# Paired adjacency loads over 32-partition blocks, one accumulator half per slot, and the output stage moved from the Vector engine to Scalar and GpSimd

A Trainium2 kernel in raw Bass, reviewed for correctness before it was run.

## The reference

~~~python
import numpy as np
import jax
import jax.numpy as jnp
def _softmax(x, axis=-1):
    return jax.nn.softmax(x, axis=axis)
def _gelu(x):
    return jax.nn.gelu(x, approximate=True)
def _silu(x):
    return jax.nn.silu(x)
def _sigmoid(x):
    return jax.nn.sigmoid(x)
def _layernorm(x, axis=-1, eps=1e-05):
    m = jnp.mean(x, axis=axis, keepdims=True)
    v = jnp.var(x, axis=axis, keepdims=True)
    return (x - m) / jnp.sqrt(v + eps)
def _scatter_add(tgt, idx, src, axis=0):
    return tgt.at[idx].add(src)
def _segment_sum(src, seg, n):
    return jax.ops.segment_sum(src, seg, n)
kernel_name = 'mk_adj_preln_d1_adj_r2_a017d9'
def setup_inputs(seed: int=0):
    np.random.seed(seed)
    _w = jnp.asarray
    def _rec_inputs():
        import jax
        import jax.numpy as jnp
        _gk = jax.random.key(seed)
        x = -0.0002928 + 1 * jax.random.normal(jax.random.fold_in(_gk, 1), (8192, 256), jnp.float32)
        _w = (1.0 + jnp.arange(8192, dtype=jnp.float32)) ** (-0.5)
        _w = _w / _w.mean()
        _pij = jnp.clip(0.000244141 * _w[:, None] * _w[None, :], 0.0, 1.0)
        _a = jax.random.uniform(jax.random.fold_in(_gk, 2), (8192, 8192)) < _pij
        _a = jnp.logical_or(_a, jnp.eye(8192, dtype=bool))
        _af = _a.astype(jnp.float32)
        _af = _af * jax.random.uniform(jax.random.fold_in(_gk, 3), (8192, 8192), jnp.float32, 0.05, 1)
        adj = _af
        return (x, adj)
    x, adj = _rec_inputs()
    def _L0_gnn_setup():
        import jax, jax.numpy as jnp
        import numpy as np
        EPS = 1e-08
        key = jax.random.key(seed)
        k1, k2, k3, k4 = jax.random.split(key, 4)
        N, IN, OUT = (4096, 256, 256)
        x = jax.random.normal(k1, (N, IN), dtype=jnp.float32)
        adj = jax.random.uniform(k2, (N, N), dtype=jnp.float32)
        W = jax.random.normal(k3, (OUT, IN), dtype=jnp.float32) * (1.0 / np.sqrt(IN))
        b = jax.random.normal(k4, (OUT,), dtype=jnp.float32) * 0.01
        return {'x': x, 'adj': adj, 'W': W, 'b': b}
    _L0_gnn_all = _L0_gnn_setup()
    _L0_gnn_in = {k: v for k, v in _L0_gnn_all.items() if k in ('W', 'b')}
    del _L0_gnn_all
    return {'x': x, 'adj': adj, 'L0_gnn_W': _L0_gnn_in['W'], 'L0_gnn_b': _L0_gnn_in['b']}
def reference(x, adj, L0_gnn_W, L0_gnn_b):
    import jax
    import jax.numpy as jnp
    def _L0_gnn_ref(x, adj, W, b):
        import jax, jax.numpy as jnp
        import numpy as np
        EPS = 1e-08
        deg = adj.sum(axis=1)
        dis = (deg + EPS) ** (-0.5)
        a_norm = dis[:, None] * adj * dis[None, :]
        h = a_norm @ x
        return h @ W.T + b
    h = jnp.maximum(_layernorm(x, axis=-1), 0.0)
    x = x + _L0_gnn_ref(h, adj, L0_gnn_W, L0_gnn_b)
    return x
_drawn_inputs = setup_inputs
def setup_inputs(seed=0):
    import zlib
    import numpy as np
    out = dict(_drawn_inputs(seed))
    spreads = {}
    factors = {'L0_gnn_b': 7.393}
    for name, (base, spread) in spreads.items():
        noise = np.random.default_rng([zlib.crc32(name.encode()), seed]).standard_normal(out[name].shape)
        drawn = base * np.exp(spread * noise) if base else spread * noise
        out[name] = jnp.asarray(drawn.astype(out[name].dtype))
    for name, factor in factors.items():
        out[name] = (out[name] * factor).astype(out[name].dtype)
    return out
~~~

## The kernel before

This version passed the check below.

~~~python
from contextlib import ExitStack
import concourse.bass as bass
from concourse import mybir
F32 = mybir.dt.float32
F32R = mybir.dt.float32r
ALU = mybir.AluOpType
ACT = mybir.ActivationFunctionType
AX_X = mybir.AxisListType.X
LN_EPS = 1e-5
DEG_EPS = 1e-8
def gnn_block_kernel(nc, x, adj, W, b, out, part_dram):
    N, FD = x.shape
    T = 128
    B = 32
    Q = T // B
    S = 4
    UC = 1024
    RUN = UC // Q
    M = UC // T
    NC = N // UC
    HC = 2
    G = S * HC
    NQ = N // (S * T)
    QP = NQ // NC
    FH = FD // T
    ACT_SUMS = 3
    assert QP == 2 and FH == 2 and NC == 8 and M == HC * 4
    L_UNITS = QP * NC * (NC - 1) // 2
    UNITS = L_UNITS + QP * NC * (NC + 1) // 2
    L_TURNS = NQ - QP
    FIRST_M = NC
    D_UNITS = NC + QP * NC * (NC - 1) // 2
    def counted(eng, name, start):
        reg = eng.alloc_register(name)
        eng.reg_mov(reg, start)
        return reg
    adj_rows = adj.rearrange("(r p) c -> p r c", p=T)
    adj_blocks = adj.rearrange("(r b i) (c a l) -> r c a i b l", b=Q, i=B, a=Q, l=RUN)
    x_rows = x.rearrange("(r p) f -> p r f", p=T)
    x_cols = x.rearrange("(c a m j) f -> c a j m f", a=Q, m=M, j=B)
    out_rows = out.rearrange("(r p) f -> p r f", p=T)
    with ExitStack() as ctx:
        def sb(name, shape, dt=F32):
            return ctx.enter_context(nc.sbuf_tensor(name, shape, dt))
        def pb(name, shape):
            return ctx.enter_context(nc.psum_tensor(name, shape, F32))
        def sem(name):
            return ctx.enter_context(nc.semaphore(name))
        hs = sb("hs", [T, NC * M, 2 * FD], F32R)
        mt = sb("mt", [T, S, UC])
        dt_ = sb("dt_", [T, S, UC])
        tt = sb("tt", [T, 2, UC])
        hi = sb("hi", [T, 4, 4 * T], F32R)
        lo = sb("lo", [T, 4, 4 * T], F32R)
        lsum = sb("lsum", [T, QP, S * Q * NC])
        dsum = sb("dsum", [T, QP, S * NC])
        z = sb("z", [T, QP, S * Q])
        dq = sb("dq", [T, QP, S])
        nx = sb("nx", [T, M, FD])
        part = sb("part", [T, S, FD])
        b_bc = sb("b_bc", [T, FD])
        w_sb = sb("w_sb", [T, FH, FD])
        wT = sb("wT", [T, FH, FD])
        totT = sb("totT", [T, FH, T])
        ident = sb("ident", [T, T])
        same = sb("same", [T, T])
        zeros = sb("zeros", [T, T], F32R)
        stats = sb("stats", [T, M, 6])
        mv = sb("mv", [T, M, 2])
        vare = sb("vare", [T, M])
        rstd = sb("rstd", [T, M])
        dege = sb("dege", [T, QP * S * Q])
        disq = sb("disq", [T, QP * S * Q])
        mhalf = sb("mhalf", [T, QP * S * Q])
        disx = sb("disx", [T, M])
        dis = sb("dis", [T, NQ * S])
        tot = dt_[:, 0, :].rearrange("p (s f) -> p s f", s=S)
        xb = dt_[:, 1, :].rearrange("p (s f) -> p s f", s=S)
        acc = [pb(f"acc{s}", [T, 512]) for s in range(S)]
        fin_t = pb("fin_t", [T, 512])
        fin_o = pb("fin_o", [T, 512])
        deg_ps = pb("deg_ps", [T, 512])
        m_loaded = [sem(f"m_loaded{s}") for s in range(S)]
        p0_loaded = [sem(f"p0_loaded{s}") for s in range(S)]
        d_loaded = [sem(f"d_loaded{s}") for s in range(S)]
        tt_ready = sem("tt_ready")
        hi_ready = sem("hi_ready")
        lo_ready = sem("lo_ready")
        pieces_used = sem("pieces_used")
        m_summed = sem("m_summed")
        m_summed_dve = sem("m_summed_dve")
        p0_summed = sem("p0_summed")
        d_summed = sem("d_summed")
        quad_summed = sem("quad_summed")
        dsum_clear = sem("dsum_clear")
        z_ready = sem("z_ready")
        spread_ready = sem("spread_ready")
        dege_ready = sem("dege_ready")
        disq_ready = sem("disq_ready")
        disx_ready = sem("disx_ready")
        dis_ready = sem("dis_ready")
        nx_loaded = sem("nx_loaded")
        stats_done = sem("stats_done")
        mv_done = sem("mv_done")
        vare_ready = sem("vare_ready")
        rstd_ready = sem("rstd_ready")
        nx_scaled = sem("nx_scaled")
        nx_ready = sem("nx_ready")
        hs_hi = sem("hs_hi")
        hs_ready = sem("hs_ready")
        half_read = sem("half_read")
        acc_read = sem("acc_read")
        part_stored = sem("part_stored")
        zero_stored = sem("zero_stored")
        tot_loaded = sem("tot_loaded")
        tot_used = sem("tot_used")
        totT_ready = sem("totT_ready")
        fin_ready = sem("fin_ready")
        xb_loaded = sem("xb_loaded")
        xb_ready = sem("xb_ready")
        o_ready = sem("o_ready")
        o_stored = sem("o_stored")
        w_loaded = sem("w_loaded")
        b_loaded = sem("b_loaded")
        wT_psum = sem("wT_psum")
        wT_ready = sem("wT_ready")
        ident_ready = sem("ident_ready")
        same_ready = sem("same_ready")
        fills_ready = sem("fills_ready")
        SAME_STEPS = 2 * Q
        FILLS = 5
        block = ctx.enter_context(nc.Block())
        @block.sync
        def _(sp):
            def load_p0(R, c, t, s):
                if t > 0:
                    sp.wait_ge(p0_summed, (t - 1) * S + s + 1)
                sp.dma_start(mt[:, s, :], adj_rows[:, R * S + s, c * UC:(c + 1) * UC]).then_inc(p0_loaded[s], 16)
            def load_m(R, c, u1, s, summed=True):
                src = adj_blocks[bass.ds(R * S + s, 1), bass.ds(c, 1)].rearrange("r c a i b l -> (r c a) i b l")
                sp.compute_val(src.offset * 4)
                if u1 is None:
                    sp.wait_ge(p0_summed, (FIRST_M - 1) * S + s + 1)
                else:
                    turned = sp.compute_val(u1 * S + (s + 1))
                    sums = sp.compute_val(u1 * ACT_SUMS + (s + 1))
                    sums_dve = sp.compute_val(u1 + 1)
                    sp.wait_ge(tt_ready, turned)
                    if summed and s < ACT_SUMS:
                        sp.wait_ge(m_summed, sums)
                    elif summed:
                        sp.wait_ge(m_summed_dve, sums_dve)
                for b_ in range(Q):
                    sp.dma_start(mt[:, s, b_ * RUN:(b_ + 1) * RUN], src[:, :, b_, :]).then_inc(m_loaded[s], 16)
            def load_d(R, c, d1, s):
                src = adj_rows[:, bass.ds(R * S + s, 1), bass.ds(c * UC, UC)]
                sp.compute_val(src.offset * 4)
                if d1 is not None:
                    sp.wait_ge(d_summed, d1 * S + (s + 1))
                sp.dma_start(dt_[:, s:s + 1, :], src).then_inc(d_loaded[s], 16)
            def both(R, i, u1, d1):
                for s in range(S):
                    load_m(R, i, u1, s)
                    load_d(R, NC - 1 - i, d1, s)
            u_reg = counted(sp, "sp_u", 0)
            d_reg = counted(sp, "sp_d", NC - 1)
            def loop_both(R, first, end):
                with sp.Fori(first, end) as i:
                    both(R, i, sp.snap(u_reg), sp.snap(d_reg))
                    sp.reg_add(u_reg, u_reg, 1)
                    sp.reg_add(d_reg, d_reg, 1)
            def loop_only_d(R, first, end):
                with sp.Fori(first, end) as i:
                    for s in range(S):
                        load_d(R, NC - 1 - i, sp.snap(d_reg), s)
                    sp.reg_add(d_reg, d_reg, 1)
            def loop_only_m(R, first, end, summed=True):
                with sp.Fori(first, end) as c:
                    for s in range(S):
                        load_m(R, c, sp.snap(u_reg), s, summed)
                    sp.reg_add(u_reg, u_reg, 1)
            for R in range(QP):
                for i in range(NC // 2):
                    t = R * (NC // 2) + i
                    for s in range(S):
                        load_d(R, NC - 1 - i, t - 1 if t > 0 else None, s)
                        load_p0(R, i, t, s)
            both(QP, 0, None, NC - 1)
            sp.reg_add(d_reg, d_reg, 1)
            loop_only_d(QP, 1, NC - 1)
            loop_both(QP + 1, 0, 1)
            loop_only_d(QP + 1, 1, NC - 1)
            with sp.Fori(2, NC // 2) as P:
                with sp.Fori(0, QP) as h:
                    loop_both(P * QP + h, 0, P)
                    loop_only_d(P * QP + h, P, NC - P)
            with sp.Fori(0, QP) as h:
                loop_both(NC // 2 * QP + h, 0, NC // 2)
            with sp.Fori(NC // 2 + 1, NC) as P:
                with sp.Fori(0, QP) as h:
                    loop_both(P * QP + h, 0, NC - P)
                    loop_only_m(P * QP + h, NC - P, P)
            for s in range(S):
                load_m(0, 0, L_UNITS - 1, s)
            sp.reg_mov(u_reg, L_UNITS)
            loop_only_m(0, 1, NC, summed=False)
            loop_only_m(1, 0, NC, summed=False)
            with sp.Fori(1, NC) as P:
                with sp.Fori(0, QP) as h:
                    loop_only_m(P * QP + h, P, NC, summed=False)
        @block.tensor
        def _(pe):
            def products(u, c, k):
                s, half = k // HC, k % HC
                pe.wait_ge(lo_ready, u * G + (k + 1))
                for j in range(4):
                    tile = c * M + (half * 4 + j)
                    pe.matmul(acc[s][:, :], hi[:, k % 4, j * T:(j + 1) * T], hs[:, bass.ds(tile, 1), :],
                              start=False, stop=True, skip_group_check=True)
                    last = pe.matmul(acc[s][:, 0:FD], lo[:, k % 4, j * T:(j + 1) * T], hs[:, bass.ds(tile, 1), 0:FD],
                                     start=False, stop=True, skip_group_check=True)
                last.then_inc(pieces_used, 1)
            def clear(turn, s):
                if not (isinstance(turn, int) and turn == 0):
                    pe.wait_ge(acc_read, (turn - 1) * S + (s + 1))
                pe.matmul(acc[s][:, 0:2], zeros[:, :], zeros[:, 0:2], start=True, stop=True, skip_group_check=True)
            def spread(P):
                pe.wait_ge(z_ready, (P + 1) * (QP * Q))
                pe.matmul(deg_ps[:, 0:QP * S * Q], same[:, :], z[:, :, :], start=True, stop=True
                          ).then_inc(spread_ready, 1)
            def turn_total(n, s):
                pe.wait_ge(acc_read, (n + L_TURNS) * S + (s + 1))
                for f in range(FH):
                    last = pe.transpose(fin_t[:, f * T:(f + 1) * T], tot[:, s, f * T:(f + 1) * T], ident[:, :])
                last.then_inc(tot_used, 1)
            def times_w(n, s):
                pe.wait_ge(totT_ready, n * S + (s + 1))
                if not (isinstance(n, int) and n == 0 and s == 0):
                    pe.wait_ge(o_ready, n * S + s)
                for f in range(FH):
                    last = pe.matmul(fin_o[:, 0:FD], totT[:, f, :], wT[:, f, :], start=(f == 0), stop=(f == FH - 1))
                last.then_inc(fin_ready, 1)
            def unit(u, c, turn=None, finish=None, spreads=None, new_h=False):
                if new_h:
                    pe.wait_ge(hs_ready, (c + 1) * M)
                for k in range(G):
                    if turn is not None and k % HC == 0:
                        clear(turn, k // HC)
                    products(u, c, k)
                    if spreads is not None and k == 0:
                        spread(spreads)
                    if finish is not None:
                        if 2 <= k <= 5:
                            times_w(finish, k - 2)
                        if 1 <= k <= 4:
                            turn_total(finish, k - 1)
            pe.wait_ge(ident_ready, 2)
            pe.wait_ge(same_ready, SAME_STEPS)
            pe.wait_ge(fills_ready, FILLS)
            pe.wait_ge(w_loaded, 16)
            for f in range(FH):
                for o in range(FH):
                    last = pe.transpose(fin_t[:, (f * FH + o) * T:(f * FH + o + 1) * T],
                                        w_sb[:, o, f * T:(f + 1) * T], ident[:, :])
            last.then_inc(wT_psum, 1)
            pe.wait_ge(wT_ready, 1)
            spread(0)
            for h in range(QP):
                unit(h, 0, turn=h, new_h=True)
            u_reg = counted(pe, "pe_u", QP)
            def next_unit(c, **kw):
                unit(pe.snap(u_reg), c, **kw)
                pe.reg_add(u_reg, u_reg, 1)
            def loop_units(first, end, new_h=False):
                with pe.Fori(first, end) as c:
                    next_unit(c, new_h=new_h)
            with pe.Fori(2, NC) as P:
                for h in range(QP):
                    next_unit(0, turn=P * QP + (h - QP), spreads=P - 1 if h == 0 else None)
                    loop_units(1, P, new_h=True)
            unit(L_UNITS, 0, turn=L_TURNS, spreads=NC - 1)
            pe.reg_mov(u_reg, L_UNITS + 1)
            loop_units(1, NC, new_h=True)
            next_unit(0, turn=L_TURNS + 1, finish=0)
            loop_units(1, NC)
            with pe.Fori(1, NC - 1) as P:
                for h in range(QP):
                    next_unit(P, turn=P * QP + (h + L_TURNS), finish=P * QP + (h - 1))
                    loop_units(P + 1, NC)
            for h in range(QP):
                R = NQ - QP + h
                unit(UNITS - QP + h, NC - 1, turn=L_TURNS + R, finish=R - 1)
            for s in range(S):
                turn_total(NQ - 1, s)
                times_w(NQ - 1, s)
        @block.scalar
        def _(act):
            def upper(u, k):
                g = u * G + k
                s, half = k // HC, k % HC
                if half == 0:
                    act.wait_ge(tt_ready, u * S + (s + 1))
                if not (isinstance(u, int) and u == 0 and k < 4):
                    act.wait_ge(pieces_used, g - 3)
                nc.scalar.activation(hi[:, k % 4, :], tt[:, s % 2, half * 4 * T:(half + 1) * 4 * T], ACT.Copy
                                     ).then_inc(hi_ready, 1)
            def sum_m(h, c, s):
                for b_ in range(Q):
                    at = bass.ds((s * Q + b_) * NC + c, 1)
                    last = nc.scalar.activation(mt[:, s, b_ * RUN:(b_ + 1) * RUN], mt[:, s, b_ * RUN:(b_ + 1) * RUN], ACT.Copy,
                                                accum_out=lsum[:, h, at])
                last.then_inc(m_summed, 1)
            def sum_d(h, i, d, s):
                act.wait_ge(d_loaded[s], (d + 1) * 16)
                at = bass.ds(s * NC + (NC - 1) - i, 1)
                nc.scalar.activation(dt_[:, s, :], dt_[:, s, :], ACT.Copy, accum_out=dsum[:, h, at]
                                     ).then_inc(d_summed, 1)
            def relu(P):
                act.wait_ge(nx_scaled, (P + 1) * M)
                nc.scalar.activation(nx[:, :, :], nx[:, :, :], ACT.Relu).then_inc(nx_ready, 1)
            def hs_upper(P, m):
                if m == 0:
                    act.wait_ge(disx_ready, (P + 1) * Q)
                    act.wait_ge(nx_ready, P + 1)
                nc.scalar.activation(hs[:, bass.ds(P * M + m, 1), 0:FD], nx[:, m:m + 1, :], ACT.Copy,
                                     scale=disx[:, m:m + 1]).then_inc(hs_hi, 1)
            def copy_total(n, s):
                act.wait_ge(tot_used, n * S + (s + 1))
                if not (isinstance(n, int) and n == 0 and s == 0):
                    act.wait_ge(fin_ready, n * S + s)
                nc.scalar.activation(totT[:, :, :], fin_t[:, 0:FD], ACT.Copy).then_inc(totT_ready, 1)
            HS_AFTER = {4: (0, 1, 2), 5: (3, 4, 5), 6: (6, 7)}
            def unit(u, h=None, c=None, i=None, d=None, finish=None, builds=None, norms=None):
                for k in range(G):
                    upper(u, k)
                    if builds is not None:
                        for m in HS_AFTER.get(k, ()):
                            hs_upper(builds, m)
                    if finish is not None and 3 <= k <= 6:
                        copy_total(finish, k - 3)
                    if k % HC == HC - 1:
                        s = k // HC
                        if c is not None and s < ACT_SUMS:
                            sum_m(h, c, s)
                        if d is not None:
                            sum_d(h, i, d, s)
                if norms is not None:
                    relu(norms)
            u_reg = counted(act, "act_u", QP)
            d_reg = counted(act, "act_d", NC)
            def next_both(h, i, u=None, **kw):
                unit(act.snap(u_reg) if u is None else u, h=h, c=i, i=i, d=act.snap(d_reg), **kw)
                if u is None:
                    act.reg_add(u_reg, u_reg, 1)
                act.reg_add(d_reg, d_reg, 1)
            def loop_both(h, first, end):
                with act.Fori(first, end) as i:
                    next_both(h, i)
            def loop_only_d(h, first, end):
                with act.Fori(first, end) as i:
                    for s in range(S):
                        sum_d(h, i, act.snap(d_reg), s)
                    act.reg_add(d_reg, d_reg, 1)
            def loop_only_m(first, end, h=None):
                with act.Fori(first, end) as c:
                    unit(act.snap(u_reg), h=h, c=c if h is not None else None)
                    act.reg_add(u_reg, u_reg, 1)
            def sums_free(R):
                act.wait_ge(dsum_clear, R - 1)
            act.wait_ge(fills_ready, FILLS)
            for h in range(QP):
                for i in range(NC // 2):
                    for s in range(S):
                        sum_d(h, i, h * (NC // 2) + i, s)
                if h == 0:
                    relu(0)
                    act.wait_ge(wT_psum, 1)
                    nc.scalar.activation(wT[:, :, :], fin_t[:, :], ACT.Copy).then_inc(wT_ready, 1)
            for m in range(M):
                hs_upper(0, m)
            for h in range(QP):
                sums_free(QP + h)
                next_both(h, 0, u=h, norms=1 if h == 1 else None)
                loop_only_d(h, 1, NC - 1)
            with act.Fori(2, NC // 2) as P:
                for h in range(QP):
                    sums_free(P * QP + h)
                    next_both(h, 0, builds=P - 1 if h == 0 else None, norms=P if h == 1 else None)
                    loop_both(h, 1, P)
                    loop_only_d(h, P, NC - P)
            P = NC // 2
            for h in range(QP):
                sums_free(P * QP + h)
                next_both(h, 0, builds=P - 1 if h == 0 else None, norms=P if h == 1 else None)
                loop_both(h, 1, P)
            with act.Fori(NC // 2 + 1, NC - 1) as P:
                for h in range(QP):
                    sums_free(P * QP + h)
                    next_both(h, 0, builds=P - 1 if h == 0 else None, norms=P if h == 1 else None)
                    loop_both(h, 1, NC - P)
                    loop_only_m(NC - P, P, h)
            P = NC - 1
            for h in range(QP):
                sums_free(P * QP + h)
                next_both(h, 0, builds=P - 1 if h == 0 else None, norms=P if h == 1 else None)
                loop_only_m(1, P, h)
            unit(L_UNITS, builds=NC - 1)
            act.reg_mov(u_reg, L_UNITS + 1)
            def next_unit(**kw):
                unit(act.snap(u_reg), **kw)
                act.reg_add(u_reg, u_reg, 1)
            loop_only_m(1, NC)
            next_unit(finish=0)
            loop_only_m(1, NC)
            with act.Fori(1, NC - 1) as P:
                for h in range(QP):
                    next_unit(finish=P * QP + (h - 1))
                    loop_only_m(P + 1, NC)
            for h in range(QP):
                unit(UNITS - QP + h, finish=NQ - QP + h - 1)
            for s in range(S):
                copy_total(NQ - 1, s)
        @block.vector
        def _(dve):
            def turn_slot(u, s):
                dve.wait_ge(m_loaded[s], (u + 1) * (16 * Q))
                nc.vector.transpose(tt[:, s % 2, :].rearrange("p (m b i) -> p b m i", m=M, b=Q),
                                    mt[:, s, :].rearrange("p (b m j) -> p b m j", b=Q, m=M)).then_inc(tt_ready, 1)
            def lower(u, k):
                s, half = k // HC, k % HC
                dve.wait_ge(hi_ready, u * G + (k + 1))
                nc.vector.tensor_tensor(lo[:, k % 4, :], tt[:, s % 2, half * 4 * T:(half + 1) * 4 * T],
                                        hi[:, k % 4, :].bitcast(F32), ALU.subtract).then_inc(lo_ready, 1)
            def sum_m(h, c, s):
                nc.vector.tensor_reduce(
                    lsum[:, h, :].rearrange("p (s c) -> p s c", c=NC)[:, s * Q:(s + 1) * Q, bass.ds(c, 1)],
                    mt[:, s, :].rearrange("p (b l) -> p b l", b=Q), AX_X, ALU.add).then_inc(m_summed_dve, 1)
            def read_acc(turn, u, s, dst, other):
                dve.wait_ge(pieces_used, u * G + HC * (s + 1))
                if other is None:
                    step = nc.vector.tensor_copy(dst, acc[s][:, FD:2 * FD])
                else:
                    step = nc.vector.tensor_tensor(dst, acc[s][:, FD:2 * FD], other, ALU.add)
                step.then_inc(half_read, 1)
                dve.wait_ge(half_read, turn * S + (s + 1))
                nc.vector.tensor_tensor(dst, acc[s][:, 0:FD], dst, ALU.add).then_inc(acc_read, 1)
            def spill(turn, u, s):
                if not (isinstance(turn, int) and turn == 0):
                    dve.wait_ge(part_stored, turn * 16)
                read_acc(turn, u, s, part[:, s, :], None)
            def full(n, u, s):
                dve.wait_ge(tot_loaded, (n + 1) * 16)
                read_acc(n + L_TURNS, u, s, tot[:, s, :], tot[:, s, :])
            def output(n, s):
                dve.wait_ge(fin_ready, n * S + (s + 1))
                dve.wait_ge(xb_ready, n + 1)
                nc.vector.scalar_tensor_tensor(out=xb[:, s, :], in0=fin_o[:, 0:FD],
                                               scalar=dis[:, bass.ds(n * S + s, 1)], in1=xb[:, s, :],
                                               op0=ALU.mult, op1=ALU.add).then_inc(o_ready, 1)
            def quad_sums(R, h, u, d):
                dve.wait_ge(d_summed, d * S)
                if u is not None:
                    dve.wait_ge(m_summed, u * ACT_SUMS)
                    dve.wait_ge(m_summed_dve, u)
                nc.vector.tensor_reduce(z[:, h, :], lsum[:, h, :].rearrange("p (s c) -> p s c", c=NC),
                                        AX_X, ALU.add).then_inc(quad_summed, 1)
                nc.vector.tensor_reduce(dq[:, h, :], dsum[:, h, :].rearrange("p (s c) -> p s c", c=NC),
                                        AX_X, ALU.add).then_inc(quad_summed, 1)
                dve.wait_ge(quad_summed, (R + 1) * 2)
                for b_ in range(Q):
                    p = slice(b_ * B, (b_ + 1) * B)
                    zb = z[p, h, :].rearrange("p (s b) -> p s b", b=Q)[:, :, b_]
                    nc.vector.tensor_tensor(zb, zb, dq[p, h, :], ALU.add).then_inc(z_ready, 1)
                nc.vector.memset(dsum[:, h, :], 0.0).then_inc(dsum_clear, 1)
            def x_stats(P, ms):
                for m in ms:
                    if m == 0:
                        dve.wait_ge(nx_loaded, (P + 1) * (16 * Q))
                    nc.vector.bn_stats(stats[:, m, :], nx[:, m, :]).then_inc(stats_done, 1)
            def x_aggr(P):
                for m in range(M):
                    nc.vector.bn_aggr(mv[:, m, :], stats[:, m, :]).then_inc(mv_done, 1)
            def x_var(P):
                dve.wait_ge(mv_done, (P + 1) * M)
                nc.vector.tensor_scalar(vare[:, :], mv[:, :, 1], LN_EPS, None, ALU.add).then_inc(vare_ready, 1)
            def x_scale(P, ms):
                for m in ms:
                    if m == 0:
                        dve.wait_ge(rstd_ready, P + 1)
                    nc.vector.tensor_scalar(nx[:, m, :], nx[:, m, :], mv[:, m, 0:1], rstd[:, m:m + 1],
                                            ALU.subtract, ALU.mult).then_inc(nx_scaled, 1)
            def deg_eps(P):
                dve.wait_ge(spread_ready, P + 1)
                nc.vector.tensor_scalar(dege[:, :], deg_ps[:, 0:QP * S * Q], DEG_EPS, None, ALU.add
                                        ).then_inc(dege_ready, 1)
            def place_dis(P):
                dve.wait_ge(disq_ready, P + 1)
                for a in range(Q):
                    p = slice(a * B, (a + 1) * B)
                    nc.vector.tensor_copy(disx[p, :], disq[p, a * M:(a + 1) * M]).then_inc(disx_ready, 1)
                for b_ in range(Q):
                    p = slice(b_ * B, (b_ + 1) * B)
                    nc.vector.tensor_copy(dis[p, bass.ds(P * (QP * S), QP * S)],
                                          disq[p, :].rearrange("p (r b) -> p r b", b=Q)[:, :, b_]
                                          ).then_inc(dis_ready, 1)
            def hs_lower(P, ms):
                for m in ms:
                    dve.wait_ge(hs_hi, P * M + (m + 1))
                    tile = bass.ds(P * M + m, 1)
                    nc.vector.scalar_tensor_tensor(out=hs[:, tile, FD:2 * FD], in0=nx[:, m:m + 1, :],
                                                   scalar=disx[:, m:m + 1], in1=hs[:, tile, 0:FD].bitcast(F32),
                                                   op0=ALU.mult, op1=ALU.subtract).then_inc(hs_ready, 1)
            READ_AT = [0, 1, 2, 4]
            HS_AFTER = {5: (0, 1, 2), 6: (3, 4, 5), 7: (6, 7)}
            def unit(u, h=None, c=None, spills=None, finish=None, builds=None, norms=None, ends=False):
                for k in range(G):
                    if k in READ_AT:
                        s = READ_AT.index(k)
                        if spills is not None:
                            spill(spills, u - 1, s)
                        if finish is not None:
                            full(finish, u - 1, s)
                    if norms is not None and k == 2:
                        dve.wait_ge(stats_done, (norms + 1) * M)
                    lower(u, k)
                    if norms is not None and 5 <= k <= 6:
                        x_scale(norms, range((k - 5) * M // 2, (k - 4) * M // 2))
                    if k % HC == 0 and not (ends and k + HC == G):
                        if not (isinstance(u, int) and u == 0 and k == 0):
                            dve.wait_ge(lo_ready, u * G + k)
                        turn_slot(u, k // HC + 1) if k + HC < G else turn_slot(u + 1, 0)
                    if c is not None and k == G - 2:
                        sum_m(h, c, S - 1)
                    if norms is not None:
                        if k < 2:
                            x_stats(norms, range(k * M // 2, (k + 1) * M // 2))
                        if k == 2:
                            x_aggr(norms)
                        if k == 3:
                            x_var(norms)
                    if builds is not None:
                        if k == 2:
                            deg_eps(builds)
                        if k == 3:
                            place_dis(builds)
                        hs_lower(builds, HS_AFTER.get(k, ()))
                    if finish is not None and k >= 4:
                        output(finish, k - 4)
            u_reg = counted(dve, "dve_u", QP)
            d_reg = counted(dve, "dve_d", NC + QP * (NC - 1))
            def next_unit(**kw):
                unit(dve.snap(u_reg), **kw)
                dve.reg_add(u_reg, u_reg, 1)
            def loop_units(first, end, h=None):
                with dve.Fori(first, end) as c:
                    next_unit(h=h, c=c if h is not None else None)
            dve.wait_ge(fills_ready, FILLS)
            for h in range(QP):
                for i in range(NC // 2):
                    for s in range(S):
                        t = h * (NC // 2) + i
                        dve.wait_ge(p0_loaded[s], (t + 1) * 16)
                        nc.vector.tensor_reduce(dsum[:, h, s * NC + i:s * NC + i + 1], mt[:, s, :], AX_X, ALU.add
                                                ).then_inc(p0_summed, 1)
                if h == 0:
                    x_stats(0, range(M))
                    dve.wait_ge(stats_done, M)
                    x_aggr(0)
                    x_var(0)
                    x_scale(0, range(M))
                dve.wait_ge(p0_summed, (h + 1) * (NC // 2) * S)
                quad_sums(h, h, None, (h + 1) * (NC // 2))
            deg_eps(0)
            place_dis(0)
            hs_lower(0, range(M))
            turn_slot(0, 0)
            for h in range(QP):
                unit(h, h=h, c=0, spills=0 if h else None, norms=1 if h else None)
                quad_sums(QP + h, h, h + 1, NC + (NC - 1) * (h + 1))
            with dve.Fori(2, NC) as P:
                for h in range(QP):
                    next_unit(h=h, c=0, spills=P * QP + (h - QP - 1), builds=P - 1 if h == 0 else None,
                              norms=P if h == 1 else None)
                    loop_units(1, P, h)
                    with dve.Fori(P, NC) as i:
                        dve.reg_add(d_reg, d_reg, 1)
                    quad_sums(P * QP + h, h, dve.snap(u_reg), dve.snap(d_reg))
            unit(L_UNITS, spills=L_TURNS - 1, builds=NC - 1)
            dve.reg_mov(u_reg, L_UNITS + 1)
            loop_units(1, NC)
            dve.wait_ge(dis_ready, NC * Q)
            next_unit(finish=0)
            loop_units(1, NC)
            with dve.Fori(1, NC - 1) as P:
                for h in range(QP):
                    next_unit(finish=P * QP + (h - 1))
                    loop_units(P + 1, NC)
            for h in range(QP):
                unit(UNITS - QP + h, finish=NQ - QP + h - 1, ends=(h == QP - 1))
            for s in range(S):
                full(NQ - 1, UNITS - 1, s)
                output(NQ - 1, s)
        @block.gpsimd
        def _(pool):
            def load_nx(P):
                if not (isinstance(P, int) and P == 0):
                    pool.wait_ge(hs_ready, P * M)
                for a in range(Q):
                    pool.dma_start(nx[a * B:(a + 1) * B, :, :],
                                   x_cols[bass.ds(P, 1), a].rearrange("c j m f -> (c j) m f")
                                   ).then_inc(nx_loaded, 16)
            def power_var(P):
                pool.wait_ge(vare_ready, P + 1)
                nc.gpsimd.tensor_tensor(rstd[:, :], vare[:, :], mhalf[:, 0:M], ALU.pow).then_inc(rstd_ready, 1)
            def power_deg(P):
                pool.wait_ge(dege_ready, P + 1)
                nc.gpsimd.tensor_tensor(disq[:, :], dege[:, :], mhalf[:, :], ALU.pow).then_inc(disq_ready, 1)
            def store_part(R):
                pool.wait_ge(acc_read, (R - (QP - 1)) * S)
                pool.dma_start(part_dram[:, bass.ds(R * S, S), :], part[:, :, :]).then_inc(part_stored, 16)
            def load_last(n):
                if not (isinstance(n, int) and n == 0):
                    pool.wait_ge(tot_used, n * S)
                    pool.wait_ge(o_stored, n * 16)
                pool.dma_start(tot, part_dram[:, bass.ds(n * S, S), :]).then_inc(tot_loaded, 16)
                pool.dma_start(xb, x_rows[:, bass.ds(n * S, S), :]).then_inc(xb_loaded, 16)
                pool.wait_ge(xb_loaded, (n + 1) * 16)
                nc.gpsimd.tensor_tensor(xb, xb, b_bc[:, :].rearrange("p (s f) -> p s f", s=1).to_broadcast([T, S, FD]),
                                        ALU.add).then_inc(xb_ready, 1)
            def store_out(n):
                pool.wait_ge(o_ready, (n + 1) * S)
                if isinstance(n, int):
                    rows = n * S
                else:
                    pool.reg_add(out_reg, out_reg, S)
                    rows = pool.snap(out_reg, min_val=S, max_val=(NQ - 1) * S)
                pool.dma_start(out_rows[:, bass.ds(rows, S), :], xb).then_inc(o_stored, 16)
            load_nx(0)
            pool.dma_start(w_sb[:, :, :], W.rearrange("(q p) f -> p q f", p=T)).then_inc(w_loaded, 16)
            pool.dma_start(b_bc[:, :], b.partition_broadcast(T)).then_inc(b_loaded, 16)
            nc.gpsimd.memset(lsum[:, :, :], 0.0).then_inc(fills_ready, 1)
            nc.gpsimd.memset(dsum[:, :, :], 0.0).then_inc(fills_ready, 1)
            nc.gpsimd.memset(mhalf[:, :], -0.5).then_inc(fills_ready, 1)
            nc.gpsimd.memset(zeros[:, :].bitcast(F32), 0.0).then_inc(fills_ready, 1)
            nc.gpsimd.memset(part[:, :, :], 0.0).then_inc(fills_ready, 1)
            nc.gpsimd.memset(ident[:, :], 0.0).then_inc(ident_ready, 1)
            nc.gpsimd.memset(same[:, :], 0.0).then_inc(same_ready, 1)
            pool.wait_ge(ident_ready, 1)
            nc.gpsimd.affine_select(out=ident[:, :], in_=ident[:, :], compare_op=ALU.not_equal, fill=1.0, base=0,
                                    pattern=[[-1, T]], channel_multiplier=1).then_inc(ident_ready, 1)
            for n, off in enumerate(range(-(Q - 1), Q)):
                pool.wait_ge(same_ready, n + 1)
                nc.gpsimd.affine_select(out=same[:, :], in_=same[:, :], compare_op=ALU.not_equal, fill=1.0,
                                        base=off * B, pattern=[[-1, T]], channel_multiplier=1
                                        ).then_inc(same_ready, 1)
            pool.wait_ge(fills_ready, FILLS)
            for R in range(QP):
                pool.dma_start(part_dram[:, R * S:(R + 1) * S, :], part[:, :, :]).then_inc(zero_stored, 16)
            pool.wait_ge(zero_stored, 16 * QP)
            power_var(0)
            power_deg(0)
            load_nx(1)
            power_var(1)
            store_part(QP)
            with pool.Fori(2, NC) as P:
                power_deg(P - 1)
                store_part(P * QP - 1)
                load_nx(P)
                power_var(P)
                store_part(P * QP)
            power_deg(NC - 1)
            store_part(NQ - 1)
            pool.wait_ge(part_stored, 16 * (NQ - QP))
            pool.wait_ge(b_loaded, 16)
            pool.wait_ge(d_summed, D_UNITS * S)
            load_last(0)
            store_out(0)
            out_reg = counted(pool, "pool_out", 0)
            with pool.Fori(1, NQ) as n:
                load_last(n)
                store_out(n)
            pool.wait_ge(o_stored, 16 * NQ)
_INS = ["x", "adj", "L0_gnn_W", "L0_gnn_b"]
def kernel(**inputs):
    import numpy as _np
    import concourse.bacc as _bacc
    from concourse import mybir as _mybir
    from concourse.bass_utils import run_bass_kernel_spmd as _run
    nc = _bacc.Bacc("TRN2", target_bir_lowering=False, num_devices=1)
    arrays, args = {}, []
    for name in _INS:
        a = _np.ascontiguousarray(inputs[name])
        arrays[f"in_{name}_dram"] = a
        args.append(nc.dram_tensor(f"in_{name}_dram", a.shape, _mybir.dt.from_np(a.dtype), kind="ExternalInput").ap())
    shape = inputs["x"].shape
    out = nc.dram_tensor("out_0_dram", shape, _mybir.dt.float32, kind="ExternalOutput").ap()
    part = nc.dram_tensor("part_dram", (128, shape[0] // 128, shape[1]), _mybir.dt.float32, kind="Internal").ap()
    gnn_block_kernel(nc, *args, out, part)
    r = _run(nc, [arrays], core_ids=[0])
    return r.results[0]["out_0_dram"]
~~~

## The change

The change lightens the Vector engine and the sync queue. Adjacency blocks are fetched for two slots at a time, in four DMAs of 32 partitions each, under one semaphore per pair. All three split-precision products now accumulate into the same 256 PSUM columns, so one Vector instruction drains an accumulator where two were needed. The final row scaling moves to the Scalar engine, which writes a `res` buffer, and GpSimd adds it to `x + b` before the store.

~~~diff
--- before.py
+++ after.py
@@ -13,8 +13,9 @@
     T = 128
     B = 32
     Q = T // B
     S = 4
+    V = 2
     UC = 1024
     RUN = UC // Q
     M = UC // T
     NC = N // UC
@@ -34,9 +35,9 @@
         reg = eng.alloc_register(name)
         eng.reg_mov(reg, start)
         return reg
     adj_rows = adj.rearrange("(r p) c -> p r c", p=T)
-    adj_blocks = adj.rearrange("(r b i) (c a l) -> r c a i b l", b=Q, i=B, a=Q, l=RUN)
+    adj_blocks = adj.rearrange("(r i) (c a l) -> a i r c l", i=B, a=Q, l=RUN)
     x_rows = x.rearrange("(r p) f -> p r f", p=T)
     x_cols = x.rearrange("(c a m j) f -> c a j m f", a=Q, m=M, j=B)
     out_rows = out.rearrange("(r p) f -> p r f", p=T)
     with ExitStack() as ctx:
@@ -75,13 +76,14 @@
         disx = sb("disx", [T, M])
         dis = sb("dis", [T, NQ * S])
         tot = dt_[:, 0, :].rearrange("p (s f) -> p s f", s=S)
         xb = dt_[:, 1, :].rearrange("p (s f) -> p s f", s=S)
+        res = dt_[:, 2, :].rearrange("p (s f) -> p s f", s=S)
         acc = [pb(f"acc{s}", [T, 512]) for s in range(S)]
         fin_t = pb("fin_t", [T, 512])
         fin_o = pb("fin_o", [T, 512])
         deg_ps = pb("deg_ps", [T, 512])
-        m_loaded = [sem(f"m_loaded{s}") for s in range(S)]
+        m_loaded = [sem(f"m_loaded{v}") for v in range(S // V)]
         p0_loaded = [sem(f"p0_loaded{s}") for s in range(S)]
         d_loaded = [sem(f"d_loaded{s}") for s in range(S)]
         tt_ready = sem("tt_ready")
         hi_ready = sem("hi_ready")
@@ -107,9 +109,8 @@
         nx_scaled = sem("nx_scaled")
         nx_ready = sem("nx_ready")
         hs_hi = sem("hs_hi")
         hs_ready = sem("hs_ready")
-        half_read = sem("half_read")
         acc_read = sem("acc_read")
         part_stored = sem("part_stored")
         zero_stored = sem("zero_stored")
         tot_loaded = sem("tot_loaded")
@@ -117,8 +118,9 @@
         totT_ready = sem("totT_ready")
         fin_ready = sem("fin_ready")
         xb_loaded = sem("xb_loaded")
         xb_ready = sem("xb_ready")
+        res_ready = sem("res_ready")
         o_ready = sem("o_ready")
         o_stored = sem("o_stored")
         w_loaded = sem("w_loaded")
         b_loaded = sem("b_loaded")
@@ -135,34 +137,37 @@
             def load_p0(R, c, t, s):
                 if t > 0:
                     sp.wait_ge(p0_summed, (t - 1) * S + s + 1)
                 sp.dma_start(mt[:, s, :], adj_rows[:, R * S + s, c * UC:(c + 1) * UC]).then_inc(p0_loaded[s], 16)
-            def load_m(R, c, u1, s, summed=True):
-                src = adj_blocks[bass.ds(R * S + s, 1), bass.ds(c, 1)].rearrange("r c a i b l -> (r c a) i b l")
-                sp.compute_val(src.offset * 4)
+            def load_m(R, c, u1, v, summed=True):
+                src = [adj_blocks[a, :, bass.ds((R * S + v * V) * Q, V * Q), bass.ds(c, 1), :] for a in range(Q)]
+                for a in range(Q):
+                    sp.compute_val(src[a].offset * 4)
                 if u1 is None:
-                    sp.wait_ge(p0_summed, (FIRST_M - 1) * S + s + 1)
+                    sp.wait_ge(p0_summed, (FIRST_M - 1) * S + (v + 1) * V)
                 else:
-                    turned = sp.compute_val(u1 * S + (s + 1))
-                    sums = sp.compute_val(u1 * ACT_SUMS + (s + 1))
+                    turned = sp.compute_val(u1 * S + (v + 1) * V)
+                    sums = sp.compute_val(u1 * ACT_SUMS + min((v + 1) * V, ACT_SUMS))
                     sums_dve = sp.compute_val(u1 + 1)
                     sp.wait_ge(tt_ready, turned)
-                    if summed and s < ACT_SUMS:
+                    if summed:
                         sp.wait_ge(m_summed, sums)
-                    elif summed:
-                        sp.wait_ge(m_summed_dve, sums_dve)
-                for b_ in range(Q):
-                    sp.dma_start(mt[:, s, b_ * RUN:(b_ + 1) * RUN], src[:, :, b_, :]).then_inc(m_loaded[s], 16)
+                        if v == 1:
+                            sp.wait_ge(m_summed_dve, sums_dve)
+                for a in range(Q):
+                    sp.dma_start(mt[a * B:(a + 1) * B, v * V:(v + 1) * V, :].rearrange("i s (b l) -> i (s b) l", b=Q),
+                                 src[a].rearrange("i r c l -> i (r c) l")).then_inc(m_loaded[v], 16)
             def load_d(R, c, d1, s):
                 src = adj_rows[:, bass.ds(R * S + s, 1), bass.ds(c * UC, UC)]
                 sp.compute_val(src.offset * 4)
                 if d1 is not None:
                     sp.wait_ge(d_summed, d1 * S + (s + 1))
                 sp.dma_start(dt_[:, s:s + 1, :], src).then_inc(d_loaded[s], 16)
             def both(R, i, u1, d1):
-                for s in range(S):
-                    load_m(R, i, u1, s)
-                    load_d(R, NC - 1 - i, d1, s)
+                for v in range(S // V):
+                    load_m(R, i, u1, v)
+                    for s in range(v * V, (v + 1) * V):
+                        load_d(R, NC - 1 - i, d1, s)
             u_reg = counted(sp, "sp_u", 0)
             d_reg = counted(sp, "sp_d", NC - 1)
             def loop_both(R, first, end):
                 with sp.Fori(first, end) as i:
@@ -175,10 +180,10 @@
                         load_d(R, NC - 1 - i, sp.snap(d_reg), s)
                     sp.reg_add(d_reg, d_reg, 1)
             def loop_only_m(R, first, end, summed=True):
                 with sp.Fori(first, end) as c:
-                    for s in range(S):
-                        load_m(R, c, sp.snap(u_reg), s, summed)
+                    for v in range(S // V):
+                        load_m(R, c, sp.snap(u_reg), v, summed)
                     sp.reg_add(u_reg, u_reg, 1)
             for R in range(QP):
                 for i in range(NC // 2):
                     t = R * (NC // 2) + i
@@ -199,10 +204,10 @@
             with sp.Fori(NC // 2 + 1, NC) as P:
                 with sp.Fori(0, QP) as h:
                     loop_both(P * QP + h, 0, NC - P)
                     loop_only_m(P * QP + h, NC - P, P)
-            for s in range(S):
-                load_m(0, 0, L_UNITS - 1, s)
+            for v in range(S // V):
+                load_m(0, 0, L_UNITS - 1, v)
             sp.reg_mov(u_reg, L_UNITS)
             loop_only_m(0, 1, NC, summed=False)
             loop_only_m(1, 0, NC, summed=False)
             with sp.Fori(1, NC) as P:
@@ -214,10 +219,12 @@
                 s, half = k // HC, k % HC
                 pe.wait_ge(lo_ready, u * G + (k + 1))
                 for j in range(4):
                     tile = c * M + (half * 4 + j)
-                    pe.matmul(acc[s][:, :], hi[:, k % 4, j * T:(j + 1) * T], hs[:, bass.ds(tile, 1), :],
-                              start=False, stop=True, skip_group_check=True)
+                    for half_h in (0, 1):
+                        pe.matmul(acc[s][:, 0:FD], hi[:, k % 4, j * T:(j + 1) * T],
+                                  hs[:, bass.ds(tile, 1), half_h * FD:(half_h + 1) * FD],
+                                  start=False, stop=True, skip_group_check=True)
                     last = pe.matmul(acc[s][:, 0:FD], lo[:, k % 4, j * T:(j + 1) * T], hs[:, bass.ds(tile, 1), 0:FD],
                                      start=False, stop=True, skip_group_check=True)
                 last.then_inc(pieces_used, 1)
             def clear(turn, s):
@@ -234,10 +241,8 @@
                     last = pe.transpose(fin_t[:, f * T:(f + 1) * T], tot[:, s, f * T:(f + 1) * T], ident[:, :])
                 last.then_inc(tot_used, 1)
             def times_w(n, s):
                 pe.wait_ge(totT_ready, n * S + (s + 1))
-                if not (isinstance(n, int) and n == 0 and s == 0):
-                    pe.wait_ge(o_ready, n * S + s)
                 for f in range(FH):
                     last = pe.matmul(fin_o[:, 0:FD], totT[:, f, :], wT[:, f, :], start=(f == 0), stop=(f == FH - 1))
                 last.then_inc(fin_ready, 1)
             def unit(u, c, turn=None, finish=None, spreads=None, new_h=False):
@@ -325,20 +330,26 @@
                 nc.scalar.activation(hs[:, bass.ds(P * M + m, 1), 0:FD], nx[:, m:m + 1, :], ACT.Copy,
                                      scale=disx[:, m:m + 1]).then_inc(hs_hi, 1)
             def copy_total(n, s):
                 act.wait_ge(tot_used, n * S + (s + 1))
-                if not (isinstance(n, int) and n == 0 and s == 0):
-                    act.wait_ge(fin_ready, n * S + s)
                 nc.scalar.activation(totT[:, :, :], fin_t[:, 0:FD], ACT.Copy).then_inc(totT_ready, 1)
+            def scale_rows(n, s):
+                act.wait_ge(fin_ready, n * S + (s + 1))
+                nc.scalar.activation(res[:, s, :], fin_o[:, 0:FD], ACT.Copy, scale=dis[:, bass.ds(n * S + s, 1)]
+                                     ).then_inc(res_ready, 1)
             HS_AFTER = {4: (0, 1, 2), 5: (3, 4, 5), 6: (6, 7)}
             def unit(u, h=None, c=None, i=None, d=None, finish=None, builds=None, norms=None):
                 for k in range(G):
                     upper(u, k)
                     if builds is not None:
                         for m in HS_AFTER.get(k, ()):
                             hs_upper(builds, m)
                     if finish is not None and 3 <= k <= 6:
+                        if k > 3:
+                            scale_rows(finish, k - 4)
                         copy_total(finish, k - 3)
+                    if finish is not None and k == 7:
+                        scale_rows(finish, S - 1)
                     if k % HC == HC - 1:
                         s = k // HC
                         if c is not None and s < ACT_SUMS:
                             sum_m(h, c, s)
@@ -419,12 +430,14 @@
             for h in range(QP):
                 unit(UNITS - QP + h, finish=NQ - QP + h - 1)
             for s in range(S):
                 copy_total(NQ - 1, s)
+                scale_rows(NQ - 1, s)
         @block.vector
         def _(dve):
             def turn_slot(u, s):
-                dve.wait_ge(m_loaded[s], (u + 1) * (16 * Q))
+                if s % V == 0:
+                    dve.wait_ge(m_loaded[s // V], (u + 1) * (16 * Q))
                 nc.vector.transpose(tt[:, s % 2, :].rearrange("p (m b i) -> p b m i", m=M, b=Q),
                                     mt[:, s, :].rearrange("p (b m j) -> p b m j", b=Q, m=M)).then_inc(tt_ready, 1)
             def lower(u, k):
                 s, half = k // HC, k % HC
@@ -437,27 +450,18 @@
                     mt[:, s, :].rearrange("p (b l) -> p b l", b=Q), AX_X, ALU.add).then_inc(m_summed_dve, 1)
             def read_acc(turn, u, s, dst, other):
                 dve.wait_ge(pieces_used, u * G + HC * (s + 1))
                 if other is None:
-                    step = nc.vector.tensor_copy(dst, acc[s][:, FD:2 * FD])
+                    nc.vector.tensor_copy(dst, acc[s][:, 0:FD]).then_inc(acc_read, 1)
                 else:
-                    step = nc.vector.tensor_tensor(dst, acc[s][:, FD:2 * FD], other, ALU.add)
-                step.then_inc(half_read, 1)
-                dve.wait_ge(half_read, turn * S + (s + 1))
-                nc.vector.tensor_tensor(dst, acc[s][:, 0:FD], dst, ALU.add).then_inc(acc_read, 1)
+                    nc.vector.tensor_tensor(dst, acc[s][:, 0:FD], other, ALU.add).then_inc(acc_read, 1)
             def spill(turn, u, s):
                 if not (isinstance(turn, int) and turn == 0):
                     dve.wait_ge(part_stored, turn * 16)
                 read_acc(turn, u, s, part[:, s, :], None)
             def full(n, u, s):
                 dve.wait_ge(tot_loaded, (n + 1) * 16)
                 read_acc(n + L_TURNS, u, s, tot[:, s, :], tot[:, s, :])
-            def output(n, s):
-                dve.wait_ge(fin_ready, n * S + (s + 1))
-                dve.wait_ge(xb_ready, n + 1)
-                nc.vector.scalar_tensor_tensor(out=xb[:, s, :], in0=fin_o[:, 0:FD],
-                                               scalar=dis[:, bass.ds(n * S + s, 1)], in1=xb[:, s, :],
-                                               op0=ALU.mult, op1=ALU.add).then_inc(o_ready, 1)
             def quad_sums(R, h, u, d):
                 dve.wait_ge(d_summed, d * S)
                 if u is not None:
                     dve.wait_ge(m_summed, u * ACT_SUMS)
@@ -543,10 +547,8 @@
                             deg_eps(builds)
                         if k == 3:
                             place_dis(builds)
                         hs_lower(builds, HS_AFTER.get(k, ()))
-                    if finish is not None and k >= 4:
-                        output(finish, k - 4)
             u_reg = counted(dve, "dve_u", QP)
             d_reg = counted(dve, "dve_d", NC + QP * (NC - 1))
             def next_unit(**kw):
                 unit(dve.snap(u_reg), **kw)
@@ -598,9 +600,8 @@
             for h in range(QP):
                 unit(UNITS - QP + h, finish=NQ - QP + h - 1, ends=(h == QP - 1))
             for s in range(S):
                 full(NQ - 1, UNITS - 1, s)
-                output(NQ - 1, s)
         @block.gpsimd
         def _(pool):
             def load_nx(P):
                 if not (isinstance(P, int) and P == 0):
@@ -627,9 +628,12 @@
                 pool.wait_ge(xb_loaded, (n + 1) * 16)
                 nc.gpsimd.tensor_tensor(xb, xb, b_bc[:, :].rearrange("p (s f) -> p s f", s=1).to_broadcast([T, S, FD]),
                                         ALU.add).then_inc(xb_ready, 1)
             def store_out(n):
-                pool.wait_ge(o_ready, (n + 1) * S)
+                pool.wait_ge(xb_ready, n + 1)
+                pool.wait_ge(res_ready, n * S + S)
+                nc.gpsimd.tensor_tensor(xb, xb, res, ALU.add).then_inc(o_ready, 1)
+                pool.wait_ge(o_ready, n + 1)
                 if isinstance(n, int):
                     rows = n * S
                 else:
                     pool.reg_add(out_reg, out_reg, S)
~~~

## The check

The check is the build for the chip, then a run in the instruction-level simulator with its race detector on. The run must end, and the outputs must be finite and agree with the reference within bounds. The ways it can end:

A. it passes
B. a data race: two accesses to the same memory (SBUF, PSUM or DRAM) that nothing orders, a PSUM bank conflict among them
C. a semaphore race: a wait that different increments can meet, or an increment or clear that is not ordered with a wait and can change what the wait sees
D. deadlock or hang: instructions wait on each other for ever, whether the build finds the cycle, the simulator stops, or the run times out
E. NaN or inf turns up in an output or on the way
F. wrong values: finite, but they differ from the reference by more than the check allows
G. a read of memory that was never written or still holds another tile's data, or an access out of bounds
H. the build refuses the kernel: no space, an operand or instruction that the hardware rules do not allow, or a check of the builder such as low-precision accumulation
I. the chip stops the program with an error

## The review, before the run

**Load layout.** The old code put `adj[r*128+b*32+i, c*1024+a*256+l]` at `mt[a*32+i, s, b*256+l]`. The new `r` counts 32-row blocks and starts at `(R*S + v*V) * Q`. The merged `(s b)` index therefore gives row `(R*4+2v+s)*128 + b*32 + i`, the same element. The largest start is (60+2)*4 = 248, and 248+8 = 256 is the exact extent. In the destination, `(s b)` merges cleanly since 4*256 = 1024.

**`m_loaded[v]`.** Four DMAs of 16 make 64 per unit and pair, and `turn_slot` waits `(u + 1) * (16 * Q)` at the even slot. The odd slot follows on the same in-order engine. The next pair's load waits `tt_ready >= u1*4 + (v+1)*2`, so the old increments were consumed first.

**`mt` reuse.** ACT rewrites slots 0–2 in place. Pair 0 waits `m_summed >= 3u+2`; pair 1 waits `3u+3` plus `m_summed_dve`. The first unit waits `p0_summed` 30 and 32. All are exact.

**Deadlock over the pairs.** DVE stops in `turn_slot(u+1, 0)` at k=6, before its own `sum_m`. Pair 0 does not wait for `m_summed_dve`, only for ACT's sums after k=1 and k=3. ACT can finish unit u because `upper(u,7)` needs only `pieces_used` 8u+4. Pair 1 needs the DVE sum, which comes before DVE asks for slot 2 of the next unit. The `load_d` calls between the pairs wait only on ACT sums of the previous d unit.

**Accumulators.** `clear` (start=True) resets the bits of the whole bank. The first product overwrites columns 2–255 and adds to zero in 0–1; later products accumulate. The sum is still hi·hs_hi + hi·hs_lo + lo·hs_hi. Nothing reads columns 256–511. `acc_read` still rises once per slot and turn, so `clear` and `turn_total` keep their counts. Dropping `half_read` is safe because the second, dependent Vector instruction is gone.

**`fin_o` and `totT`.** PE lost its `o_ready` wait and ACT lost the `fin_ready` wait in `copy_total`. ACT runs `scale_rows(s-1)` before `copy_total(s)`. So `totT_ready` for s implies the earlier `fin_o` read is complete, and the `fin_ready` wait in `scale_rows(s-1)` protects `totT`. At s=0 the k=7 `scale_rows(finish, S - 1)` of the previous turn does the same. In-order ACT completion is already relied on by `sum_m`, where only the last of four activations increments.

**ACT against PE.** `times_w(s)` at PE k=s+2 needs `copy_total(s)` at ACT k=s+3, whose `upper` needs from PE only `pieces_used` 8u+s. `scale_rows(3)` at k=7 needs `times_w(3)` at PE k=5. There is no cycle. The tail pairs the calls one to one.

**`res`.** It occupies `dt_[:, 2, :]`. The write for n+1 comes after `fin_ready`, which traces through `totT_ready`, `tot_used`, `acc_read` and `tot_loaded` to Pool's `o_stored` wait. That wait follows Pool's read of `res` for n. Pool waits `res_ready` 4n+4, and ACT gives four per n.

**`xb`, `o_ready`.** Pool waits `xb_ready` before the second add and `o_ready` n+1 before the store. The increment is now one per n, and no other engine waits on `o_ready`. `load_last` still waits `o_stored`.

**`dis`.** ACT now reads it without its own wait. DVE's `dis_ready` wait precedes `full(0)`, and `acc_read` → PE → ACT carries the order.

**Build.** Among the new forms, `"i r c l -> i (r c) l"` merges an inner dimension of size 1, and `scale=dis[:, bass.ds(...)]` is a register-held ACT scale. The earlier code has leading size-1 merges, a register-held DVE scalar and a register-held ACT `accum_out`. SP also holds three more offsets at once. These places deserve the least trust, with the dropped `fin_o`/`totT` waits next.

**Numerics.** The same fp32 terms are summed in another order.

Chances: A 80%, B 5%, C 1%, D 3%, E 1%, F 2%, G 1%, H 6%, I 1%.

Forecast: A

## The result

The version passed the check.

## An earlier try

An earlier version of this change failed with a data race:

~~~text
RaceCondition: Single-core race (core 0)
READ(dt_) without proper synchronization with prior op WRITE(dt_) which is Pool instruction #89, but this READ is only synchronized with Pool instructions through #85.
Prior Instruction I-9612 :  PL TensorTensor wait:S[xb_loaded]>=16 out=[dt.float32@dt__set+1024:[[4096, 128], [1, 1024]]] in=[dt.float32@dt__set+1024:[[4096, 128], [1, 1024]], dt.float32@b_bc_set:[[256, 128], [0, 4], [1, 256]]] op=AluOpType.add  update:S[xb_ready]++1
Current Instruction I-9614 :  PL TensorTensor wait:S[res_ready]>=4 out=[dt.float32@dt__set+1024:[[4096, 128], [1, 1024]]] in=[dt.float32@dt__set+1024:[[4096, 128], [1, 1024]], dt.float32@dt__set+2048:[[4096, 128], [1, 1024]]] op=AluOpType.add  update:S[o_ready]++1
~~~

From that version to this one:

~~~diff
--- before.py
+++ after.py
@@ -629,6 +629,7 @@
                 nc.gpsimd.tensor_tensor(xb, xb, b_bc[:, :].rearrange("p (s f) -> p s f", s=1).to_broadcast([T, S, FD]),
                                         ALU.add).then_inc(xb_ready, 1)
             def store_out(n):
+                pool.wait_ge(xb_ready, n + 1)
                 pool.wait_ge(res_ready, n * S + S)
                 nc.gpsimd.tensor_tensor(xb, xb, res, ALU.add).then_inc(o_ready, 1)
                 pool.wait_ge(o_ready, n + 1)
~~~

## Which parts matter

Each of these was run through the same check:

- the change without its part at lines 454 to 631 (from `def output(n, s):`) of the kernel before: failed with a data race ("PsumBankConflict: PSUM bank conflict (core 0): DVE READ(fin_o) and the earlier Activation READ(fin_o) both use PSUM bank 5, partitions 0-31, and nothing orders them: the earlier instruction is Activation instruction #1520 and engine DVE is only synchronized with Activation instructions through #1519. Two engines may not access one 2048-byte PSUM bank within the same 32-partition quadrant at the same time, reads included and whether or not their bytes overlap (here partitions 0-127 on Activation and 0-127 on DVE): the bank is one single-ported RAM per par")

## Why

**The second add on `xb`.** Pool writes `xb` in `load_last` (`x + b`, incrementing `xb_ready`), and `store_out` reads it again in `nc.gpsimd.tensor_tensor(xb, xb, res, ALU.add)`. The line that orders them is `pool.wait_ge(xb_ready, n + 1)`. The earlier try lacked that line and failed. The failing add waited `res_ready` >= 4 and the earlier one `xb_loaded` >= 16, which are both the values of n = 0.

The `res_ready` wait could not stand in for the missing line. Its chain runs back through `fin_ready`, `totT_ready`, `tot_used` and `acc_read` to `tot_loaded`, whose DMA Pool issues before its first add. Nothing on that chain waits for `xb_ready`. In the kernel before, DVE's `output` waited `xb_ready` and Pool then waited `o_ready`. Removing `output` removed the only wait on `xb_ready`.

The Trainium skill's GPSIMD Engine Reference describes the stale read for partitions that a different core wrote. Here both adds cover the same partitions, so that page does not show a chip hazard. The check refuses the unordered pair all the same.

**Who reads `fin_o`.** `scale_rows` on ACT and the old `output` on DVE wait the same `fin_ready` count. With lines 454 to 631 left as before, both read `fin_o` and the run failed with a PSUM bank conflict between two reads on bank 5. Nothing orders those two reads, so the move as written does not hold with the DVE reader left in place. In this version ACT is the only reader.

**Dropped waits on `fin_o` and `totT`.** PE no longer waits `o_ready` and `copy_total` no longer waits `fin_ready`. ACT's program order now gives the `fin_o` order. It also gives the `totT` order, which PE's program order supplies a second time:

- k=3 runs `copy_total(0)`.
- k=4 to k=6 run `scale_rows(k-4)`, then `copy_total(k-3)`.
- k=7 runs `scale_rows(3)`.

`times_w(s)` waits `totT_ready` for s, and that increment follows `scale_rows(s-1)` (at s=0, `scale_rows(3)` of the turn before), the previous read of `fin_o`. `scale_rows(s-1)` waits `fin_ready`, so PE has finished with `totT` before `copy_total(s)` overwrites it. Swapping the two calls at k=4 to k=6 would remove the `fin_o` order (not run). The `totT` order would remain, because PE runs `times_w(s-1)` before `turn_total(s)`, whose `tot_used` increment `copy_total(s)` waits for.

**Accumulators.** `clear` starts a group on columns 0:2. By the Trainium skill's PSUM page, that clears the written-bits of the whole bank in the quadrants written. The first product then overwrites columns 2–255, adds to zero in 0–1, and later products add. All three products target `acc[s][:, 0:FD]`, and `read_acc` reads only those columns. Still reading `FD:2 * FD` would take columns that no matmul writes any more (not run).

**Paired loads.** Four DMAs of 16 give 64 per unit and pair, equal to `(u + 1) * (16 * Q)` with Q = 4. The wait sits at the even slot, and the odd slot follows on the same engine. After the first unit, reuse of `mt` waits `tt_ready` at u1*4 + 2 or + 4 and, where `summed` is set, `m_summed` at u1*3 + 2 or + 3. Pair 1 then adds `m_summed_dve`. A bare `(v+1)*V` for pair 1 would ask for 3*u1 + 4, one ACT sum more than the unit gives; the `min(..., ACT_SUMS)` prevents this (not run).

**`res`.** Pool reads it after `res_ready` reaches 4n + 4. ACT's next write is held through `tot_loaded`, which Pool issues only after `o_stored` for the previous n.

**Not settled.** The failing runs prove two of these points: the `xb_ready` wait, and that `scale_rows` and `output` cannot both stay as written. The paired loads, the shared accumulator half and the dropped waits are explained by reading and by the pass as a whole.

## On a chip

The pass gives no result from a chip and no timing, and nothing shown says whether the move to Scalar and GpSimd makes the kernel faster there. The PSUM page says the chip does not arbitrate bank collisions, so the `fin_o` order rests on the code's semaphores and ACT's in-order completion.

## The review in hindsight

The forecast was right. The deciding steps were two. "Pool waits `xb_ready` before the second add" names the line whose absence failed the earlier try. "ACT runs `scale_rows(s-1)` before `copy_total(s)`" replaces the two dropped waits by program order, and the pass agrees with it.

The ranking of risk was less good. The review put the least trust in the build forms, a merged dimension of size 1 and a register-held ACT scale, and gave H 6% against 5% for B. Both failing runs shown were data races in the moved output stage.

The `xb` paragraph also did not say why an engine must wait on its own increment, or that `res_ready` cannot cover it. Following that chain back ends at the `tot_loaded` DMA, which Pool issues before the first add, so the code alone shows that the line is needed. The review likewise did not say that DVE's `output` had to go because two readers of `fin_o` on the same `fin_ready` count would collide in one PSUM bank.

## What to carry to other kernels

When a step moves from one engine to another, list every wait the old step carried and find what now supplies each. Here the removed `output` held the only wait on `xb_ready`, and a second Pool add without it was a race even though Pool itself wrote the data. Before trusting a wait on another engine's later result to cover the own engine's earlier write, trace that chain back and check whether it passes through the completion of that write. Move a PSUM reader whole: two engines that read the same quadrant of one bank after the same semaphore count, with nothing else to order them, can conflict, reads included.
